# A change to a kernel

A Trainium2 kernel in Tile. Each change is traced through the code before it is run; then its result is given, and at the end why.

## The inputs

The reference program's inputs, by name, type and shape:

~~~text
x: float32 [64, 128, 256]
ctx_1024: float32 [64, 128, 256]
mask_BxSxS2_ik1: int32 [64, 128, 128]
L0_attn_W_attn: float32 [256, 768]
L0_attn_b_attn: float32 [768]
L0_attn_W_proj: float32 [256, 256]
L0_attn_b_proj: float32 [256]
L0_attn_bias_table: float32 [32, 16]
L0_xattn_Wq: float32 [256, 256]
L0_xattn_Wk: float32 [256, 256]
L0_xattn_Wv: float32 [256, 256]
L0_xattn_Wo: float32 [256, 256]
L0_ffn_w_gate: float32 [704, 256]
L0_ffn_w_up: float32 [704, 256]
L0_ffn_w_down: float32 [256, 704]
~~~

## The kernel

This version passes the check below.

~~~python
import math
from contextlib import ExitStack
import concourse.bass as bass
import concourse.tile as tile
from concourse import mybir
from concourse.masks import make_identity
from concourse._compat import with_exitstack
F32 = mybir.dt.float32
BF16 = mybir.dt.bfloat16
I32 = mybir.dt.int32
AF = mybir.ActivationFunctionType
ALU = mybir.AluOpType
AX = mybir.AxisListType
P = 128
NB, T, C = 64, 128, 256
H, DK = 16, 16
NHG, NHR = 4, 4
NBUCKET = 32
FF = 704
QB = 16
GB = 4
GT = GB * T
NEG = -(2.0**100)
EPS = 1e-5
BELOW_ONE = 1.0 - 2.0**-24
ROUND_C = 1.5 * 2.0**22
EXP_BITS = 0x7F800000
WB = 88
NKD = 6
@with_exitstack
def kernel_body(
    ctx: ExitStack,
    tc: tile.TileContext,
    x, cx, mask, wq1, wk1, wv1, bq1, bk1, bv1, wp1, bp1, table, onehot, flip,
    wq2, wk2, kone, wv2, wo2, w_gate, w_up, w_down, out,
):
    nc = tc.nc
    PSUM = bass.MemoryType.PSUM
    const = ctx.enter_context(tc.tile_pool(name="const", bufs=1))
    ps_mm = ctx.enter_context(tc.tile_pool(name="ps_mm", bufs=4, space=PSUM))
    ps_sc = ctx.enter_context(tc.tile_pool(name="ps_sc", bufs=4, space=PSUM))
    def mm_tile(name):
        return ps_mm.tile([P, 512], F32, tag="mm", name=name)
    ident = const.tile([P, P], F32, name="ident")
    make_identity(nc, ident)
    ident_b = const.tile([P, P], BF16, name="ident_b")
    nc.vector.tensor_copy(ident_b, ident)
    eps_t = const.tile([P, 1], F32, name="eps_t")
    nc.vector.memset(eps_t, EPS)
    def load_w(src, name):
        t = const.tile([P, src.shape[0] // P, src.shape[1]], F32, name=name)
        nc.sync.dma_start(t, src.rearrange("(c p) n -> p c n", p=P))
        return t
    def load_rows(src, name):
        t = const.tile([P, src.shape[1]], F32, name=name)
        nc.sync.dma_start(t, src.to_broadcast([P, src.shape[1]]))
        return t
    def load_flat(src, name):
        t = const.tile(list(src.shape), F32, name=name)
        nc.sync.dma_start(t, src)
        return t
    wk2_sb, wv2_sb = load_w(wk2, "wk2_sb"), load_w(wv2, "wv2_sb")
    wq1_sb, wk1_sb, wv1_sb = load_w(wq1, "wq1_sb"), load_w(wk1, "wk1_sb"), load_w(wv1, "wv1_sb")
    wp1_sb = load_w(wp1, "wp1_sb")
    wq2_sb, wo2_sb = load_w(wq2, "wq2_sb"), load_w(wo2, "wo2_sb")
    bq1_sb, bk1_sb, kone_sb = load_flat(bq1, "bq1_sb"), load_flat(bk1, "bk1_sb"), load_flat(kone, "kone_sb")
    bv1_sb, bp1_sb = load_rows(bv1, "bv1_sb"), load_rows(bp1, "bp1_sb")
    NPAD = 3
    pads = []
    for i in range(NPAD):
        t = const.tile([P, NHG, P], F32, name=f"pad{i}")
        nc.gpsimd.memset(t, 0.0)
        pads.append(t)
    def fp4(pool, dst, src, rows, n, tag, nm):
        nb = n // QB
        amax = pool.tile([P, nb], F32, tag=f"{tag}_amax", name=f"amax_{nm}")[:rows]
        rec = pool.tile([P, nb], F32, tag=f"{tag}_rec", name=f"rec_{nm}")[:rows]
        xn = pool.tile([P, n], F32, tag=f"{tag}_xn", name=f"xn_{nm}")[:rows]
        st = pool.tile([P, n], F32, tag=f"{tag}_st", name=f"st_{nm}")[:rows]
        def blk(ap):
            return ap.rearrange("p (b k) -> p b k", k=QB)
        def bcast(ap):
            return ap.unsqueeze(2).to_broadcast([rows, nb, QB])
        nc.vector.tensor_reduce(amax, blk(src), AX.X, ALU.max, apply_absolute_value=True)
        nc.vector.tensor_scalar(amax, amax, 1.0 / 6.0, 1e-12, ALU.mult, ALU.max)
        nc.vector.reciprocal(rec, amax)
        nc.vector.tensor_tensor(blk(xn), blk(src), bcast(rec), ALU.mult)
        nc.vector.tensor_scalar(xn, xn, BELOW_ONE, None, ALU.mult)
        nc.vector.tensor_scalar(xn.bitcast(I32), xn.bitcast(I32), 1, None, ALU.bitwise_or)
        nc.vector.tensor_scalar(st.bitcast(I32), xn.bitcast(I32), EXP_BITS, None, ALU.bitwise_and)
        nc.vector.tensor_scalar(st, st, 1.0, ROUND_C, ALU.max, ALU.mult)
        nc.vector.tensor_tensor(xn, xn, st, ALU.add)
        nc.gpsimd.tensor_tensor(xn, xn, st, ALU.subtract)
        nc.gpsimd.tensor_tensor(blk(dst), blk(xn), bcast(amax), ALU.mult)
    wgu = const.tile([P, 2, 2, FF], F32, name="wgu")
    wd = const.tile([P, NKD, C], F32, name="wd")
    bias_q = const.tile([P, NHR, NHG, T], F32, name="bias_q")
    bias_k = const.tile([P, NHR, NHG, T], F32, name="bias_k")
    with tc.tile_pool(name="bprep", bufs=1) as bp, tc.tile_pool(
        name="bdram", bufs=1, space=bass.MemoryType.DRAM
    ) as bd:
        tab_sb = bp.tile([NBUCKET + 1, H], F32, name="tab_sb")
        nc.scalar.dma_start(tab_sb, table)
        oh_sb = bp.tile([NBUCKET + 1, 2, 256], F32, name="oh_sb")
        nc.scalar.dma_start(oh_sb, onehot)
        flip_sb = bp.tile([P, P], F32, name="flip_sb")
        nc.scalar.dma_start(flip_sb, flip)
        line = mm_tile("line")
        nc.tensor.matmul(line[:H, :], tab_sb, oh_sb.rearrange("b o j -> b (o j)"), start=True, stop=True)
        line_sb = bp.tile([H, 2, 256], F32, name="line_sb")
        nc.vector.tensor_copy(line_sb.rearrange("h o j -> h (o j)"), line[:H, :])
        line_d = bd.tile([H, 2, 256], F32, name="line_d")
        nc.sync.dma_start(line_d, line_sb)
        for o, dst in ((0, bias_q), (1, bias_k)):
            rev = bp.tile([P, NHR, NHG, T], F32, name=f"rev{o}")
            for r in range(NHR):
                src = bass.AP(
                    tensor=line_d.tensor,
                    offset=line_d.offset + r * 512 + o * 256,
                    ap=[[1, P], [NHR * 512, NHG], [1, T]],
                )
                nc.sync.dma_start(rev[:, r], src)
            for r in range(NHR):
                fp = mm_tile(f"fl{o}{r}")
                nc.tensor.matmul(fp, flip_sb, rev[:, r].rearrange("p g t -> p (g t)"), start=True, stop=True)
                nc.scalar.copy(dst[:, r].rearrange("p g t -> p (g t)"), fp)
    with tc.tile_pool(name="wprep", bufs=1) as wpool:
        for m, src in ((0, w_gate), (1, w_up)):
            wn = wpool.tile([P, 8, C], F32, tag="wn", name=f"wn{m}")
            wf = wn.rearrange("p a k -> p (a k)")
            nc.scalar.dma_start(wn[:WB], src.rearrange("(a p) k -> p a k", p=WB))
            fp4(wpool, wf[:WB], wf[:WB], WB, 8 * C, "w", f"w{m}")
            for a in range(8):
                tp = mm_tile(f"wt{m}{a}")
                for k in range(2):
                    nc.tensor.transpose(tp[:, k * P : k * P + WB], wn[:WB, a, k * P : (k + 1) * P], ident[:WB, :WB])
                nc.scalar.copy(
                    wgu[:, :, m, a * WB : (a + 1) * WB],
                    tp[:, : 2 * P].rearrange("p (k n) -> p k n", k=2)[:, :, :WB],
                )
        wn = wpool.tile([P, 2, FF], F32, tag="wn", name="wnd")
        wf = wn.rearrange("p a k -> p (a k)")
        nc.scalar.dma_start(wn, w_down.rearrange("(a p) k -> p a k", p=P))
        fp4(wpool, wf, wf, P, 2 * FF, "w", "wd")
        for kt in range(NKD):
            kn = min(P, FF - kt * P)
            tp = mm_tile(f"wdt{kt}")
            for a in range(2):
                nc.tensor.transpose(tp[:kn, a * P : (a + 1) * P], wn[:, a, kt * P : kt * P + kn], ident)
            nc.scalar.copy(wd[:kn, kt, :], tp[:kn, :C])
    io = ctx.enter_context(tc.tile_pool(name="io", bufs=2))
    act = ctx.enter_context(tc.tile_pool(name="act", bufs=1))
    qk = ctx.enter_context(tc.tile_pool(name="qk", bufs=2))
    att = ctx.enter_context(tc.tile_pool(name="att", bufs=2))
    ff = ctx.enter_context(tc.tile_pool(name="ff", bufs=1))
    small = ctx.enter_context(tc.tile_pool(name="small", bufs=4))
    n_pad = [0]
    def layernorm(src, nm):
        st = small.tile([P, GB, 6], F32, tag="bn", name=f"bn_{nm}")
        mv = small.tile([P, GB, 2], F32, tag="mv", name=f"mv_{nm}")
        for b in range(GB):
            nc.vector.bn_stats(st[:, b], src[:, b])
            nc.vector.bn_aggr(mv[:, b], st[:, b])
        rs = small.tile([P, GB], F32, tag="rs", name=f"rs_{nm}")
        nc.scalar.activation(rs, mv[:, :, 1], AF.Sqrt, bias=eps_t)
        nc.vector.reciprocal(rs, rs)
        xn = act.tile([P, GB, C], F32, tag="xn", name=f"ln_{nm}")
        for b in range(GB):
            nc.vector.tensor_scalar(
                xn[:, b], src[:, b], mv[:, b, 0:1], rs[:, b : b + 1], ALU.subtract, ALU.mult
            )
        return xn
    def transposed(src, tag, nm):
        dst = act.tile([P, 2, GT], F32, tag=tag, name=f"tr_{nm}")
        for c in range(2):
            tp = mm_tile(f"tp_{nm}_{c}")
            for b in range(GB):
                nc.tensor.transpose(tp[:, b * T : (b + 1) * T], src[:, b, c * P : (c + 1) * P], ident)
            nc.scalar.copy(dst[:, c], tp)
        return dst
    def heads_t(srcT, w, tag, nm, bias=None, scale=None):
        dst = qk.tile([P, NHG, GT], F32, tag=tag, name=f"{tag}_{nm}")
        for g in range(NHG):
            pp = mm_tile(f"pp_{tag}_{nm}_{g}")
            for c in range(2):
                nc.tensor.matmul(pp, w[:, c, g * P : (g + 1) * P], srcT[:, c], start=(c == 0), stop=(c == 1))
            if bias is None:
                nc.scalar.mul(dst[:, g], pp, scale)
            elif scale is None:
                nc.scalar.activation(dst[:, g], pp, AF.Identity, bias=bias[:, g : g + 1])
            else:
                nc.vector.tensor_scalar(dst[:, g], pp, bias[:, g : g + 1], scale, ALU.add, ALU.mult)
        return dst
    def values(srcT, w, nm, bias=None):
        dst = qk.tile([P, GB, H, DK + 1], F32, tag="v", name=f"v_{nm}")
        nc.gpsimd.memset(dst[:, :, :, DK : DK + 1], 1.0)
        for b in range(GB):
            vp = mm_tile(f"vp_{nm}_{b}")
            for c in range(2):
                nc.tensor.matmul(vp[:, :C], srcT[:, c, b * T : (b + 1) * T], w[:, c], start=(c == 0), stop=(c == 1))
            v3 = vp[:, :C].rearrange("p (h d) -> p h d", d=DK)
            if bias is None:
                nc.scalar.copy(dst[:, b, :, :DK], v3)
            else:
                nc.vector.tensor_tensor(
                    dst[:, b, :, :DK], v3, bias.rearrange("p (h d) -> p h d", d=DK), ALU.add
                )
        return dst
    def scores(lhs, rhs, b, nm, nmask=None, transposed_out=False, rhs_local=False):
        cols = slice(b * T, (b + 1) * T)
        banks = [ps_sc.tile([P, NHG, T], F32, tag="sc", name=f"sc_{nm}_{r}") for r in range(NHR)]
        for g in range(NHG):
            for r in range(NHR):
                rows = slice(32 * r, 32 * r + 32)
                nc.tensor.matmul(
                    banks[r][:, g],
                    lhs[rows, g, cols],
                    rhs[rows, g, :] if rhs_local else rhs[rows, g, cols],
                    start=(nmask is None or g == 0),
                    stop=(nmask is None),
                    skip_group_check=nmask is not None,
                )
        if nmask is not None:
            for r in range(NHR):
                m, i4 = nmask[:, b], ident_b
                l, rr = (m, i4) if transposed_out else (i4, m)
                nc.tensor.matmul(
                    banks[r],
                    l,
                    rr.unsqueeze(1).to_broadcast([P, NHG, T]),
                    start=False,
                    stop=True,
                    skip_group_check=True,
                )
        return banks
    def attention(b, qT, kT, v, nm, nmask=None):
        pad = pads[n_pad[0] % NPAD]
        n_pad[0] += 1
        banks = scores(qT, kT, b, f"{nm}a", nmask)
        for r in range(NHR):
            src = banks[r]
            if nmask is None:
                src = att.tile([P, NHG, T], F32, tag="sb", name=f"sb_{nm}_{r}")
                nc.vector.tensor_tensor(src, banks[r], bias_q[:, r], ALU.add)
            nc.vector.tensor_reduce(pad[:, :, 32 * r : 32 * r + 1], src, AX.X, ALU.max, negate=True)
        pt = mm_tile(f"pt_{nm}")
        for g in range(NHG):
            nc.tensor.transpose(pt[:, g * T : (g + 1) * T], pad[:, g], ident)
        qa = att.tile([P, NHG, T], F32, tag="qa", name=f"qa_{nm}")
        nc.vector.tensor_tensor(
            qa, pt.rearrange("p (g t) -> p g t", g=NHG), qT[:, :, b * T : (b + 1) * T], ALU.add
        )
        banks = scores(kT, qa, b, f"{nm}b", nmask, transposed_out=True, rhs_local=True)
        pr = att.tile([P, NHR, NHG, T], F32, tag="pr", name=f"pr_{nm}")
        for r in range(NHR):
            src = banks[r]
            if nmask is None:
                src = pr[:, r]
                nc.vector.tensor_tensor(src, banks[r], bias_k[:, r], ALU.add)
            nc.scalar.activation(pr[:, r], src, AF.Exp)
        yp = mm_tile(f"yp_{nm}")
        y3 = yp[:, : H * (DK + 1)].rearrange("p (h d) -> p h d", d=DK + 1)
        for g in range(NHG):
            for r in range(NHR):
                h = 4 * g + r
                nc.tensor.matmul(y3[:, h], pr[:, r, g], v[:, b, h], start=True, stop=True)
        rden = small.tile([P, H], F32, tag="rden", name=f"rden_{nm}")
        nc.vector.reciprocal(rden, y3[:, :, DK])
        y = att.tile([P, C], F32, tag="y", name=f"y_{nm}")
        nc.vector.tensor_tensor(
            y.rearrange("p (h d) -> p h d", d=DK),
            y3[:, :, :DK],
            rden.unsqueeze(2).to_broadcast([P, H, DK]),
            ALU.mult,
        )
        return y
    def project(y, w, resid, dst, nm):
        tp = mm_tile(f"yt_{nm}")
        for c in range(2):
            nc.tensor.transpose(tp[:, c * P : (c + 1) * P], y[:, c * P : (c + 1) * P], ident)
        yT = att.tile([P, 2, T], F32, tag="yT", name=f"yT_{nm}")
        nc.scalar.copy(yT.rearrange("p c t -> p (c t)"), tp[:, :C])
        po = mm_tile(f"po_{nm}")
        for c in range(2):
            nc.tensor.matmul(po[:, :C], yT[:, c], w[:, c], start=(c == 0), stop=(c == 1))
        nc.vector.tensor_tensor(dst, po[:, :C], resid, ALU.add)
    for gi in range(NB // GB):
        bs = slice(gi * GB, (gi + 1) * GB)
        xg = io.tile([P, GB, C], F32, tag="xg", name=f"xg{gi}")
        nc.sync.dma_start(xg, x[bs].rearrange("b t d -> t b d"))
        cg = io.tile([P, GB, C], F32, tag="cg", name=f"cg{gi}")
        nc.sync.dma_start(cg, cx[bs].rearrange("b t d -> t b d"))
        mg = io.tile([P, GB, T], I32, tag="mg", name=f"mg{gi}")
        nc.sync.dma_start(mg, mask[bs].rearrange("b t s -> t b s"))
        lnT = transposed(layernorm(xg, f"a{gi}"), "lnT", f"a{gi}")
        qT = heads_t(lnT, wq1_sb, "qT", f"a{gi}", bq1_sb, 1.0 / math.sqrt(DK))
        kT = heads_t(lnT, wk1_sb, "kT", f"a{gi}", bk1_sb)
        v = values(lnT, wv1_sb, f"a{gi}", bv1_sb)
        xb = act.tile([P, GB, C], F32, tag="xb", name=f"xb{gi}")
        nc.gpsimd.tensor_tensor(xb, xg, bp1_sb.unsqueeze(1).to_broadcast([P, GB, C]), ALU.add)
        x1 = act.tile([P, GB, C], F32, tag="x1", name=f"x1_{gi}")
        for b in range(GB):
            y = attention(b, qT, kT, v, f"a{gi}_{b}")
            project(y, wp1_sb, xb[:, b], x1[:, b], f"a{gi}_{b}")
        nm = act.tile([P, GB, T], BF16, tag="nm", name=f"nm{gi}")
        nc.vector.tensor_scalar(nm, mg, 0.0, NEG, ALU.is_equal, ALU.mult)
        cT = transposed(cg, "cT", f"c{gi}")
        kT = heads_t(cT, wk2_sb, "kT", f"c{gi}", kone_sb)
        v = values(cT, wv2_sb, f"c{gi}")
        lnT = transposed(layernorm(x1, f"c{gi}"), "lnT", f"d{gi}")
        qT = heads_t(lnT, wq2_sb, "qT", f"c{gi}", scale=1.0 / math.sqrt(DK))
        x2 = act.tile([P, GB, C], F32, tag="x2", name=f"x2_{gi}")
        for b in range(GB):
            y = attention(b, qT, kT, v, f"c{gi}_{b}", nm)
            project(y, wo2_sb, x1[:, b], x2[:, b], f"c{gi}_{b}")
        ln = layernorm(x2, f"f{gi}")
        lnf = ln.rearrange("p b d -> p (b d)")
        fp4(ff, lnf, lnf, P, GB * C, "q", f"x{gi}")
        xT = transposed(ln, "lnT", f"f{gi}")
        og = io.tile([P, GB, C], F32, tag="og", name=f"og{gi}")
        for b in range(GB):
            cols = slice(b * T, (b + 1) * T)
            hf = ff.tile([P, FF], F32, tag="hf", name=f"hf{gi}_{b}", bufs=2)
            for half in range(2):
                nn = slice(half * (FF // 2), (half + 1) * (FF // 2))
                gp = mm_tile(f"gp{gi}_{b}_{half}")
                up = mm_tile(f"up{gi}_{b}_{half}")
                for m, dst in ((0, gp), (1, up)):
                    for c in range(2):
                        nc.tensor.matmul(
                            dst[:, : FF // 2], xT[:, c, cols], wgu[:, c, m, nn], start=(c == 0), stop=(c == 1)
                        )
                nc.scalar.activation(hf[:, nn], gp[:, : FF // 2], AF.Silu)
                nc.vector.tensor_tensor(hf[:, nn], up[:, : FF // 2], hf[:, nn], ALU.mult)
            fp4(ff, hf, hf, P, FF, "q", f"h{gi}_{b}")
            hT = ff.tile([P, NKD, T], F32, tag="hT", name=f"hT{gi}_{b}")
            for k0, k1 in ((0, 4), (4, NKD)):
                tp = mm_tile(f"ht{gi}_{b}_{k0}")
                for kt in range(k0, k1):
                    kn = min(P, FF - kt * P)
                    nc.tensor.transpose(
                        tp[:kn, (kt - k0) * T : (kt - k0 + 1) * T], hf[:, kt * P : kt * P + kn], ident
                    )
                if k0 == 0:
                    nc.scalar.copy(hT[:, 0:4].rearrange("p k t -> p (k t)"), tp)
                else:
                    nc.scalar.copy(hT[:, 4], tp[:, :T])
                    nc.scalar.copy(hT[:64, 5], tp[:64, T : 2 * T])
            po = mm_tile(f"dp{gi}_{b}")
            for kt in range(NKD):
                kn = min(P, FF - kt * P)
                nc.tensor.matmul(po[:, :C], hT[:kn, kt], wd[:kn, kt], start=(kt == 0), stop=(kt == NKD - 1))
            nc.vector.tensor_tensor(og[:, b], po[:, :C], x2[:, b], ALU.add)
        nc.scalar.dma_start(out[bs].rearrange("b t d -> t b d"), og)
def _buckets():
    import numpy as np
    max_exact = NBUCKET // 2
    hot = np.zeros((NBUCKET + 1, 255), np.float32)
    for j in range(255):
        d = j - 127
        if d < 0:
            hot[NBUCKET, j] = 1.0
            continue
        b = d
        if d >= max_exact:
            b = max_exact + int(math.log(d / max_exact) / math.log(128 / max_exact) * (NBUCKET - max_exact))
        hot[min(b, NBUCKET - 1), j] = 1.0
    both = np.zeros((NBUCKET + 1, 2, 256), np.float32)
    both[:, 0, :255] = hot[:, ::-1]
    both[:, 1, :255] = hot
    return both
def _padded_heads(w):
    import numpy as np
    o = np.zeros(w.shape[:-1] + (NHG, NHR, 32), w.dtype)
    o[..., 1 : 1 + DK] = w.reshape(w.shape[:-1] + (NHG, NHR, DK))
    return o
def _layout(i):
    import numpy as np
    wa, ba = i["L0_attn_W_attn"], i["L0_attn_b_attn"]
    def cols(w):
        return _padded_heads(w).reshape(w.shape[0], NHG * P)
    def rows(b, one=False):
        o = _padded_heads(b)
        if one:
            o[..., 0] = 1.0
        return np.ascontiguousarray(o.reshape(NHG, P).T)
    table = np.full((NBUCKET + 1, H), NEG, np.float32)
    table[:NBUCKET] = i["L0_attn_bias_table"]
    zero = np.zeros((C,), np.float32)
    return {
        "x": i["x"],
        "cx": i["ctx_1024"],
        "mask": i["mask_BxSxS2_ik1"],
        "wq1": cols(wa[:, :C]),
        "wk1": cols(wa[:, C : 2 * C]),
        "wv1": wa[:, 2 * C :],
        "bq1": rows(ba[:C]),
        "bk1": rows(ba[C : 2 * C], one=True),
        "bv1": ba[2 * C :].reshape(1, C),
        "wp1": i["L0_attn_W_proj"],
        "bp1": i["L0_attn_b_proj"].reshape(1, C),
        "table": table,
        "onehot": _buckets(),
        "flip": np.eye(P, dtype=np.float32)[::-1],
        "wq2": cols(i["L0_xattn_Wq"].T),
        "wk2": cols(i["L0_xattn_Wk"].T),
        "kone": rows(zero, one=True),
        "wv2": i["L0_xattn_Wv"].T,
        "wo2": i["L0_xattn_Wo"].T,
        "w_gate": i["L0_ffn_w_gate"],
        "w_up": i["L0_ffn_w_up"],
        "w_down": i["L0_ffn_w_down"],
    }
def kernel(**inputs):
    import numpy as _np
    import concourse.bacc as _bacc
    from concourse.bass_utils import run_bass_kernel_spmd as _run
    nc = _bacc.Bacc("TRN2", target_bir_lowering=False, num_devices=1)
    arrays, args = {}, []
    for name, a in _layout({k: _np.asarray(v) for k, v in inputs.items()}).items():
        a = _np.ascontiguousarray(a)
        arrays[f"in_{name}_dram"] = a
        args.append(nc.dram_tensor(f"in_{name}_dram", a.shape, mybir.dt.from_np(a.dtype), kind="ExternalInput").ap())
    args.append(nc.dram_tensor("out_0_dram", (NB, T, C), F32, kind="ExternalOutput").ap())
    with tile.TileContext(nc) as tc:
        kernel_body(tc, *args)
    r = _run(nc, [arrays], core_ids=[0])
    return r.results[0]["out_0_dram"]
~~~

## The check

Each version is built for the chip and then run in the instruction-level simulator with its race detector on. The run must end, and the outputs must be finite and agree with the reference within bounds. A version can fail by a data race, a semaphore race, a deadlock, NaN or inf, wrong values, a read of memory that it has not written, or a refusal by the build. The simulator fills memory that was never written with NaN and refuses most reads of bytes that still belong to an earlier tile. Tile gives a tile its slot at its first write; tiles of one tag take their slots in the order in which the code first writes them, while other ready work may be reordered; a deadlock over slots is found when the kernel is built.

## Change 1, to the kernel above

~~~diff
--- before.py
+++ after.py
@@ -18,7 +18,7 @@
 NBUCKET = 32
 FF = 704
 QB = 16
-GB = 4
+GB = 2
 GT = GB * T
 NEG = -(2.0**100)
 EPS = 1e-5
@@ -149,10 +149,10 @@
                 nc.tensor.transpose(tp[:kn, a * P : (a + 1) * P], wn[:, a, kt * P : kt * P + kn], ident)
             nc.scalar.copy(wd[:kn, kt, :], tp[:kn, :C])
     io = ctx.enter_context(tc.tile_pool(name="io", bufs=2))
-    act = ctx.enter_context(tc.tile_pool(name="act", bufs=1))
-    qk = ctx.enter_context(tc.tile_pool(name="qk", bufs=2))
+    act = ctx.enter_context(tc.tile_pool(name="act", bufs=2))
+    qk = ctx.enter_context(tc.tile_pool(name="qk", bufs=3))
     att = ctx.enter_context(tc.tile_pool(name="att", bufs=2))
-    ff = ctx.enter_context(tc.tile_pool(name="ff", bufs=1))
+    ff = ctx.enter_context(tc.tile_pool(name="ff", bufs=2))
     small = ctx.enter_context(tc.tile_pool(name="small", bufs=4))
     n_pad = [0]
     def layernorm(src, nm):
@@ -176,12 +176,12 @@
             tp = mm_tile(f"tp_{nm}_{c}")
             for b in range(GB):
                 nc.tensor.transpose(tp[:, b * T : (b + 1) * T], src[:, b, c * P : (c + 1) * P], ident)
-            nc.scalar.copy(dst[:, c], tp)
+            nc.scalar.copy(dst[:, c], tp[:, :GT])
         return dst
     def heads_t(srcT, w, tag, nm, bias=None, scale=None):
         dst = qk.tile([P, NHG, GT], F32, tag=tag, name=f"{tag}_{nm}")
         for g in range(NHG):
-            pp = mm_tile(f"pp_{tag}_{nm}_{g}")
+            pp = mm_tile(f"pp_{tag}_{nm}_{g}")[:, :GT]
             for c in range(2):
                 nc.tensor.matmul(pp, w[:, c, g * P : (g + 1) * P], srcT[:, c], start=(c == 0), stop=(c == 1))
             if bias is None:
@@ -233,94 +233,106 @@
                     skip_group_check=True,
                 )
         return banks
-    def attention(b, qT, kT, v, nm, nmask=None):
-        pad = pads[n_pad[0] % NPAD]
-        n_pad[0] += 1
-        banks = scores(qT, kT, b, f"{nm}a", nmask)
-        for r in range(NHR):
-            src = banks[r]
-            if nmask is None:
-                src = att.tile([P, NHG, T], F32, tag="sb", name=f"sb_{nm}_{r}")
-                nc.vector.tensor_tensor(src, banks[r], bias_q[:, r], ALU.add)
-            nc.vector.tensor_reduce(pad[:, :, 32 * r : 32 * r + 1], src, AX.X, ALU.max, negate=True)
-        pt = mm_tile(f"pt_{nm}")
-        for g in range(NHG):
-            nc.tensor.transpose(pt[:, g * T : (g + 1) * T], pad[:, g], ident)
-        qa = att.tile([P, NHG, T], F32, tag="qa", name=f"qa_{nm}")
-        nc.vector.tensor_tensor(
-            qa, pt.rearrange("p (g t) -> p g t", g=NHG), qT[:, :, b * T : (b + 1) * T], ALU.add
-        )
-        banks = scores(kT, qa, b, f"{nm}b", nmask, transposed_out=True, rhs_local=True)
-        pr = att.tile([P, NHR, NHG, T], F32, tag="pr", name=f"pr_{nm}")
-        for r in range(NHR):
-            src = banks[r]
-            if nmask is None:
-                src = pr[:, r]
-                nc.vector.tensor_tensor(src, banks[r], bias_k[:, r], ALU.add)
-            nc.scalar.activation(pr[:, r], src, AF.Exp)
-        yp = mm_tile(f"yp_{nm}")
-        y3 = yp[:, : H * (DK + 1)].rearrange("p (h d) -> p h d", d=DK + 1)
-        for g in range(NHG):
-            for r in range(NHR):
-                h = 4 * g + r
-                nc.tensor.matmul(y3[:, h], pr[:, r, g], v[:, b, h], start=True, stop=True)
-        rden = small.tile([P, H], F32, tag="rden", name=f"rden_{nm}")
-        nc.vector.reciprocal(rden, y3[:, :, DK])
-        y = att.tile([P, C], F32, tag="y", name=f"y_{nm}")
-        nc.vector.tensor_tensor(
-            y.rearrange("p (h d) -> p h d", d=DK),
-            y3[:, :, :DK],
-            rden.unsqueeze(2).to_broadcast([P, H, DK]),
-            ALU.mult,
-        )
-        return y
-    def project(y, w, resid, dst, nm):
-        tp = mm_tile(f"yt_{nm}")
-        for c in range(2):
-            nc.tensor.transpose(tp[:, c * P : (c + 1) * P], y[:, c * P : (c + 1) * P], ident)
-        yT = att.tile([P, 2, T], F32, tag="yT", name=f"yT_{nm}")
-        nc.scalar.copy(yT.rearrange("p c t -> p (c t)"), tp[:, :C])
-        po = mm_tile(f"po_{nm}")
-        for c in range(2):
-            nc.tensor.matmul(po[:, :C], yT[:, c], w[:, c], start=(c == 0), stop=(c == 1))
-        nc.vector.tensor_tensor(dst, po[:, :C], resid, ALU.add)
-    for gi in range(NB // GB):
+    class Attention:
+        def __init__(self, b, qT, kT, v, w, resid, dst, nm, nmask=None):
+            self.b, self.qT, self.kT, self.v, self.nm, self.nmask = b, qT, kT, v, nm, nmask
+            self.w, self.resid, self.dst = w, resid, dst
+        def maxima(self):
+            self.pad = pads[n_pad[0] % NPAD]
+            n_pad[0] += 1
+            banks = scores(self.qT, self.kT, self.b, f"{self.nm}a", self.nmask)
+            for r in range(NHR):
+                src = banks[r]
+                if self.nmask is None:
+                    src = att.tile([P, NHG, T], F32, tag="sb", name=f"sb_{self.nm}_{r}")
+                    nc.vector.tensor_tensor(src, banks[r], bias_q[:, r], ALU.add)
+                nc.vector.tensor_reduce(self.pad[:, :, 32 * r : 32 * r + 1], src, AX.X, ALU.max, negate=True)
+        def exps(self):
+            pt = mm_tile(f"pt_{self.nm}")
+            for g in range(NHG):
+                nc.tensor.transpose(pt[:, g * T : (g + 1) * T], self.pad[:, g], ident)
+            qa = att.tile([P, NHG, T], F32, tag="qa", name=f"qa_{self.nm}")
+            nc.vector.tensor_tensor(
+                qa,
+                pt.rearrange("p (g t) -> p g t", g=NHG),
+                self.qT[:, :, self.b * T : (self.b + 1) * T],
+                ALU.add,
+            )
+            banks = scores(self.kT, qa, self.b, f"{self.nm}b", self.nmask, transposed_out=True, rhs_local=True)
+            self.pr = att.tile([P, NHR, NHG, T], F32, tag="pr", name=f"pr_{self.nm}")
+            for r in range(NHR):
+                src = banks[r]
+                if self.nmask is None:
+                    src = self.pr[:, r]
+                    nc.vector.tensor_tensor(src, banks[r], bias_k[:, r], ALU.add)
+                nc.scalar.activation(self.pr[:, r], src, AF.Exp)
+        def output(self):
+            yp = mm_tile(f"yp_{self.nm}")
+            y3 = yp[:, : H * (DK + 1)].rearrange("p (h d) -> p h d", d=DK + 1)
+            for g in range(NHG):
+                for r in range(NHR):
+                    h = 4 * g + r
+                    nc.tensor.matmul(y3[:, h], self.pr[:, r, g], self.v[:, self.b, h], start=True, stop=True)
+            rden = small.tile([P, H], F32, tag="rden", name=f"rden_{self.nm}")
+            nc.vector.reciprocal(rden, y3[:, :, DK])
+            y = att.tile([P, C], F32, tag="y", name=f"y_{self.nm}")
+            nc.vector.tensor_tensor(
+                y.rearrange("p (h d) -> p h d", d=DK),
+                y3[:, :, :DK],
+                rden.unsqueeze(2).to_broadcast([P, H, DK]),
+                ALU.mult,
+            )
+            tp = mm_tile(f"yt_{self.nm}")
+            for c in range(2):
+                nc.tensor.transpose(tp[:, c * P : (c + 1) * P], y[:, c * P : (c + 1) * P], ident)
+            yT = att.tile([P, 2, T], F32, tag="yT", name=f"yT_{self.nm}")
+            nc.scalar.copy(yT.rearrange("p c t -> p (c t)"), tp[:, :C])
+            po = mm_tile(f"po_{self.nm}")
+            for c in range(2):
+                nc.tensor.matmul(po[:, :C], yT[:, c], self.w[:, c], start=(c == 0), stop=(c == 1))
+            nc.vector.tensor_tensor(self.dst, po[:, :C], self.resid, ALU.add)
+    NG = NB // GB
+    x1s, x2s = {}, {}
+    def self_units(gi):
         bs = slice(gi * GB, (gi + 1) * GB)
         xg = io.tile([P, GB, C], F32, tag="xg", name=f"xg{gi}")
         nc.sync.dma_start(xg, x[bs].rearrange("b t d -> t b d"))
+        lnT = transposed(layernorm(xg, f"a{gi}"), "lnT", f"a{gi}")
+        qT = heads_t(lnT, wq1_sb, "qT", f"a{gi}", bq1_sb, 1.0 / math.sqrt(DK))
+        kT = heads_t(lnT, wk1_sb, "kT", f"a{gi}", bk1_sb)
+        v = values(lnT, wv1_sb, f"a{gi}", bv1_sb)
+        xb = act.tile([P, GB, C], F32, tag="xb", bufs=3, name=f"xb{gi}")
+        nc.gpsimd.tensor_tensor(xb, xg, bp1_sb.unsqueeze(1).to_broadcast([P, GB, C]), ALU.add)
+        x1 = x1s[gi] = act.tile([P, GB, C], F32, tag="x1", bufs=3, name=f"x1_{gi}")
+        return [Attention(b, qT, kT, v, wp1_sb, xb[:, b], x1[:, b], f"a{gi}_{b}") for b in range(GB)]
+    def cross_units(gi):
+        bs = slice(gi * GB, (gi + 1) * GB)
         cg = io.tile([P, GB, C], F32, tag="cg", name=f"cg{gi}")
         nc.sync.dma_start(cg, cx[bs].rearrange("b t d -> t b d"))
         mg = io.tile([P, GB, T], I32, tag="mg", name=f"mg{gi}")
         nc.sync.dma_start(mg, mask[bs].rearrange("b t s -> t b s"))
-        lnT = transposed(layernorm(xg, f"a{gi}"), "lnT", f"a{gi}")
-        qT = heads_t(lnT, wq1_sb, "qT", f"a{gi}", bq1_sb, 1.0 / math.sqrt(DK))
-        kT = heads_t(lnT, wk1_sb, "kT", f"a{gi}", bk1_sb)
-        v = values(lnT, wv1_sb, f"a{gi}", bv1_sb)
-        xb = act.tile([P, GB, C], F32, tag="xb", name=f"xb{gi}")
-        nc.gpsimd.tensor_tensor(xb, xg, bp1_sb.unsqueeze(1).to_broadcast([P, GB, C]), ALU.add)
-        x1 = act.tile([P, GB, C], F32, tag="x1", name=f"x1_{gi}")
-        for b in range(GB):
-            y = attention(b, qT, kT, v, f"a{gi}_{b}")
-            project(y, wp1_sb, xb[:, b], x1[:, b], f"a{gi}_{b}")
         nm = act.tile([P, GB, T], BF16, tag="nm", name=f"nm{gi}")
         nc.vector.tensor_scalar(nm, mg, 0.0, NEG, ALU.is_equal, ALU.mult)
         cT = transposed(cg, "cT", f"c{gi}")
         kT = heads_t(cT, wk2_sb, "kT", f"c{gi}", kone_sb)
         v = values(cT, wv2_sb, f"c{gi}")
+        x1 = x1s.pop(gi)
         lnT = transposed(layernorm(x1, f"c{gi}"), "lnT", f"d{gi}")
         qT = heads_t(lnT, wq2_sb, "qT", f"c{gi}", scale=1.0 / math.sqrt(DK))
-        x2 = act.tile([P, GB, C], F32, tag="x2", name=f"x2_{gi}")
-        for b in range(GB):
-            y = attention(b, qT, kT, v, f"c{gi}_{b}", nm)
-            project(y, wo2_sb, x1[:, b], x2[:, b], f"c{gi}_{b}")
+        x2 = x2s[gi] = act.tile([P, GB, C], F32, tag="x2", bufs=3, name=f"x2_{gi}")
+        return [Attention(b, qT, kT, v, wo2_sb, x1[:, b], x2[:, b], f"c{gi}_{b}", nm) for b in range(GB)]
+    def ffn(gi):
+        bs = slice(gi * GB, (gi + 1) * GB)
+        x2 = x2s.pop(gi)
         ln = layernorm(x2, f"f{gi}")
         lnf = ln.rearrange("p b d -> p (b d)")
         fp4(ff, lnf, lnf, P, GB * C, "q", f"x{gi}")
-        xT = transposed(ln, "lnT", f"f{gi}")
-        og = io.tile([P, GB, C], F32, tag="og", name=f"og{gi}")
+        yield False
+        xT = transposed(ln, "fT", f"f{gi}")
+        hfs = []
         for b in range(GB):
             cols = slice(b * T, (b + 1) * T)
-            hf = ff.tile([P, FF], F32, tag="hf", name=f"hf{gi}_{b}", bufs=2)
+            hf = ff.tile([P, FF], F32, tag="hf", name=f"hf{gi}_{b}", bufs=3)
             for half in range(2):
                 nn = slice(half * (FF // 2), (half + 1) * (FF // 2))
                 gp = mm_tile(f"gp{gi}_{b}_{half}")
@@ -332,7 +344,14 @@
                         )
                 nc.scalar.activation(hf[:, nn], gp[:, : FF // 2], AF.Silu)
                 nc.vector.tensor_tensor(hf[:, nn], up[:, : FF // 2], hf[:, nn], ALU.mult)
-            fp4(ff, hf, hf, P, FF, "q", f"h{gi}_{b}")
+            hfs.append(hf)
+        yield False
+        for b in range(GB):
+            fp4(ff, hfs[b], hfs[b], P, FF, "q", f"h{gi}_{b}")
+        yield False
+        og = io.tile([P, GB, C], F32, tag="og", name=f"og{gi}")
+        for b in range(GB):
+            hf = hfs[b]
             hT = ff.tile([P, NKD, T], F32, tag="hT", name=f"hT{gi}_{b}")
             for k0, k1 in ((0, 4), (4, NKD)):
                 tp = mm_tile(f"ht{gi}_{b}_{k0}")
@@ -352,6 +371,48 @@
                 nc.tensor.matmul(po[:, :C], hT[:kn, kt], wd[:kn, kt], start=(kt == 0), stop=(kt == NKD - 1))
             nc.vector.tensor_tensor(og[:, b], po[:, :C], x2[:, b], ALU.add)
         nc.scalar.dma_start(out[bs].rearrange("b t d -> t b d"), og)
+        yield True
+    def units():
+        for m in range(NG + 1):
+            mine = self_units(m) if m < NG else [None] * GB
+            theirs = None
+            for b in range(GB):
+                if mine[b] is not None:
+                    yield mine[b]
+                if m >= 1:
+                    if theirs is None:
+                        theirs = cross_units(m - 1)
+                    yield theirs[b]
+    AHEAD = 2
+    feed = units()
+    flight = []
+    running = []
+    started = 0
+    n_out = 0
+    done = False
+    while not done or flight or running or started < NG:
+        due = [u for u in flight if u.stage == 2]
+        ready = [u for u in flight if u.stage == 1]
+        if ready and (done or len(ready) >= AHEAD):
+            ready[0].exps()
+            ready[0].stage = 2
+        for u in due:
+            u.output()
+            flight.remove(u)
+            n_out += 1
+        if not running and started in x2s and not any(u.dst.name == x2s[started].name for u in flight):
+            running.append(ffn(started))
+            started += 1
+        if running and next(running[0], True):
+            running.clear()
+        if not done:
+            u = next(feed, None)
+            if u is None:
+                done = True
+            else:
+                u.maxima()
+                u.stage = 1
+                flight.append(u)
 def _buckets():
     import numpy as np
     max_exact = NBUCKET // 2
~~~

### Trace

**1. Hunks in order.**
- `GB` 4→2: `GT`=256. Shapes of xg, cg, mg, lnT, qT, kT, v, nm, x1 and x2 halve; there are 32 groups.
- Pools: act 1→2 bufs, qk 2→3, ff 1→2.
- `transposed` and `heads_t`: PSUM sliced to `:GT`.
- `Attention` class: `maxima`, `exps`, `output` replace `attention`/`project`; touches pads, tags sc, mm, sb, qa, pr, y, yT, rden.
- `self_units`, `cross_units`: tiles through `x1s`/`x2s`; xb, x1, x2 get 3 bufs.
- `ffn` becomes a generator; new tag fT, hf 3 bufs, og allocated later.
- `units()` and the driver with `AHEAD = 2`.

**2. SBUF space, in bytes per partition.**
- const: idents and eps 800, weights 24576, small biases 96, rows 2048, pads 6144, wgu 11264, wd 6144, bias_q/k 16384. Sum 67456.
- io: (2048+2048+1024+2048)×2 = 14336.
- act: xn, lnT, cT, fT 4×4096, nm 1024, xb/x1/x2 3×6144. Sum 35840.
- qk: (4096+4096+2176)×3 = 31104.
- att: (2048+2048+8192+1024+1024)×2 = 28672.
- ff: (192+192+2816+2816)×2 + 8448 + 6144 = 26624.
- small: 192×4 = 768.
- Total 204800 = 200 KiB. The Trainium skill's SBUF page gives about 208 KiB usable, so 8 KiB remain. It fits.

**3. Shapes.** `tp[:, :GT]` is 256 columns, and two transposes of 128 fill exactly those. `pp[:, :GT]` takes a 256-column matmul from `srcT[:, c]`. For v, the loop over two batches fills both. The scores bank remains `[P, NHG, T]`, 512 columns, one bank. No unwritten PSUM column is read. GpSimd still receives only SBUF operands, in fp4 and xb.

**4. Pads.** Does a fourth `maxima` overwrite a pad before its `exps`? In the steady state unit u_k runs `maxima` in trip k, `exps` in trip k+2, `output` in trip k+3. Pad k%3 is rewritten in trip k+3, after the transposes that read it in code order, and dependency tracking covers the WAR. Closed by `exps` of u_k in trip k+2 standing ahead of the `maxima` of trip k+3.

**5. Driver, first trips.** `due` is computed before `exps` sets `stage = 2`, so a unit's output comes one trip after its exps.
- Trip 1: `next(feed)` runs `self_units(0)` and yields s0b0 (u1); maxima.
- Trip 2: one ready unit, below `AHEAD`; feed yields s0b1 (u2); maxima.
- Trip 3: ready=[u1,u2], due=[]; u1.exps. For m=1 the feed runs `self_units(1)` and yields s1b0 (u3).
- Trip 4: due=[u1], ready=[u2,u3]; u2.exps; u1.output writes `x1_0[:, 0]`. `next(feed)` resumes after s1b0, finds `m >= 1` and `theirs is None`, and calls `cross_units(0)`.

**6. Who has written x1_0 by then?** `cross_units(0)` does `x1 = x1s.pop(gi)` and `layernorm(x1, ...)`, whose loop `for b in range(GB)` issues `nc.vector.bn_stats(st[:, b], src[:, b])` for b=0 and b=1. The only writer of `x1_0[:, 1]` is u2's `nc.vector.tensor_tensor(self.dst, po[:, :C], self.resid, ALU.add)`, issued by `u.output()`. u2 reached stage 2 in trip 4 after `due` was built, so that output is issued in trip 5. Could dependency tracking still order it? Tracking follows code order: the read comes first, so the later write is treated as WAR after it. The half `[:, 1]` is therefore read with no earlier writer.

**7. Is there a gate?** The driver's guard `not any(u.dst.name == x2s[started].name ...)` protects only `ffn`, and is evaluated for x2. Nothing in `units()` checks that both self units have retired before `cross_units`. The suspicion stands.

**8. Middle trips.** s1b1 is u5, with output in trip 8. Trip 5 feeds s1b1, trip 6 c0b1, trip 7 s2b0, trip 8 `cross_units(1)`, after u5.output in the same trip. The steady state is right because four units are interleaved per m.

**9. Last trips.** At m=32 `mine` is `[None, None]`, so no self unit precedes `cross_units(31)`. With s31b1=u_k and c30b1=u_{k+1}, the call falls in trip k+2, one before u_k.output. The same fault recurs at the tail.

**10. Slots, for a deadlock at build.**
- qT/kT/v have 3 slots. The fourth set (a2) is written in trip 7; its slot's a0 tile has its last reader, u2.output, in trip 5.
- The fifth (c1, trip 8) replaces a1, whose last v reader u5.output comes earlier in trip 8.
- The sixth (a3, trip 11) replaces c0, finished by u6.output in trip 9.
- xn has 2 slots: the ffn's copy lives across one feed call, which makes at most one layernorm.
- hf has 3 slots. Two are held from the second ffn stage to the fourth, and the next group's `ffn` starts only after `running.clear()`, so hf never has more waiters than earlier code releases.
- x1_3 is first written after u6.output, the last reader of x1_0.

No cycle appears.

**11. ffn.** `x2_0` is protected by units in flight: c0b0 leaves in trip 7 while c0b1 has been in flight since trip 6, provided `.name` of a slice equals that of its tile; the printed lines do not define that. The fault of step 6 does not depend on it.

**12. Weighing.** The space fits and no slot cycle was found, so a build refusal or a deadlock is unlikely. The first fault met is `bn_stats` on `x1_0[:, 1]` in trip 4, certain on every schedule: half of the tile has never been written under that tile. The bytes are either untouched and NaN-filled, or remains of the earlier wprep/bprep area. Both count as a read of unwritten memory, ahead of the NaN or wrong values it would cause. The forecast is a failure on that read.

Verdict before the run: it reads memory that it has not written, or goes out of bounds (chance of passing: 3 in 100).

### Result

The version read memory that it had not written, or went out of bounds.

~~~text
RuntimeError: Attempt to read data for sbuf tensor x1_0_392 (id: 60) accessed memory that's uninitialized
~~~

## Trying a fix

Steps 5 and 6 found it: `x1_0` of the message is the tile whose half `[:, 1]` is read by `bn_stats` in trip 4, before u2.output of trip 5. Steps 7 and 9 add the missing gate and its repeat at m=32. The gate belongs before `cross_units(m - 1)`, where it serves both ends.

~~~diff
--- before.py
+++ after.py
@@ -382,4 +382,6 @@
                 if m >= 1:
                     if theirs is None:
+                        while any(u.nm.startswith(f"a{m - 1}_") for u in flight):
+                            yield False
                         theirs = cross_units(m - 1)
                     yield theirs[b]
@@ -410,5 +412,5 @@
             if u is None:
                 done = True
-            else:
+            elif u is not False:
                 u.maxima()
                 u.stage = 1
~~~

The feed now skips trip 4, so u2.output of trip 5 precedes `cross_units(0)`; one skipped trip mends m=32 too. A waiting self unit is already in stage 2 there, so the wait ends. The order of units, the space total and the reuse of pads and slots stay sound. What remains is a fault the first one hid: the guard for `ffn` rests on `.name` of a slice equalling that of its tile, which the printed lines leave open. Chance of passing: 85 in 100.

The patched version passed the check.

The run confirms the order: `cross_units(0)` now follows u2.output in trip 5, and the wait serves m=32 too. It cures the fault, though the patched version was not run on a chip. No unit is lost: at each end one trip issues no `maxima` and, with one ready unit below `AHEAD`, the next trip issues no `exps`.

## Why change 1 failed

The deciding rule is that dependency tracking follows code order: a read issued before its producer has no earlier write to be ordered behind, and tracking can only place the later write after it. Before the change, the loop `for b in range(GB)` ran `attention` and `project` for every batch before `layernorm(x1, ...)`, so code order protected the tile. A chip would be harmed: it would normalise stale bytes, giving wrong scores for that batch (not run).

The trace in hindsight. Step 6 decided it, with the trip numbers of step 5. One detail of step 4 is false: `n_pad` starts at 0 and u_1 is the first unit, so u_k takes `pads[(k - 1) % NPAD]`, not pad k%3. That pad is still rewritten in trip k+3, so the step's conclusion holds. Recounted: the space sum is 204800 bytes, and the tail fault of step 9 has k=125, call in trip 127, output in trip 128. No run reached it unmended. In the patched version everything after the first skip is one trip later: trip 128 is skipped, and in trip 129 the output precedes `cross_units(31)`. The first result settles that the build found space and no slot cycle, as steps 2 and 10 held. Step 11 rested on the unprinted `.name` of a slice. The pass supports it: had the names never matched, `ffn(0)` would have started in trip 6, before any output into `x2_0`, and read it unwritten.

To carry over. When a loop is turned into a software pipeline fed by a generator that prepares the next stage, count in every kind of round, above all at the first and last ones, where units are missing, whether every producer's final step is issued before the preparation that reads its whole tile.
